# A change to a kernel

A Trainium2 kernel in Tile for eight cores. Each change is traced through the code before it is run; then its result is given, and at the end why.

## The inputs

From the reference program:

~~~python
kernel_name = 'mk_adj_resnorm_d4_adj_r2_b4bfcc'
~~~

The reference program's inputs, by name, type and shape, before any split over the cores:

~~~text
x: bfloat16 [128, 128, 128]
adj: bfloat16 [128, 128]
L0_gnn_Wg0: bfloat16 [128, 128]
L0_gnn_bg0: bfloat16 [128]
L0_gnn_Wg1: bfloat16 [128, 128]
L0_gnn_bg1: bfloat16 [128]
L0_gnn_Wih: bfloat16 [4, 512, 128]
L0_gnn_Whh: bfloat16 [4, 512, 128]
L0_gnn_bih: bfloat16 [4, 512]
L0_gnn_bhh: bfloat16 [4, 512]
L1_gnn_W: bfloat16 [128, 384]
L2_gnn_W1: bfloat16 [256, 128]
L2_gnn_b1: bfloat16 [256]
L2_gnn_g1: bfloat16 [256]
L2_gnn_be1: bfloat16 [256]
L2_gnn_W2: bfloat16 [128, 256]
L2_gnn_b2: bfloat16 [128]
L2_gnn_g2: bfloat16 [128]
L2_gnn_be2: bfloat16 [128]
L3_gnn_W: bfloat16 [3, 128, 128]
L3_gnn_bias: bfloat16 [128]
~~~

## The kernel

This version passes the check below.

~~~python
from contextlib import ExitStack
from concourse import mybir
from concourse.libnrt import CoreAddress
from concourse.replica_groups import get_dma_mask_from_physical, logical_to_physical_core_id
bf = mybir.dt.bfloat16
f32 = mybir.dt.float32
A = mybir.ActivationFunctionType
O = mybir.AluOpType
X = mybir.AxisListType.X
GROUPS = [list(range(8))]
EPS = 1e-5
NEG = -1e30
def input_shard_spec():
    return {"x": (("core_a", "core_b", "hbm"), None, None)}
def kernel(tc, ins, outs):
    nc = tc.nc
    ins = {k: v[tuple(slice(None) for _ in v.shape)] for k, v in ins.items()}
    V, S, G, T = nc.vector, nc.scalar, nc.gpsimd, nc.tensor
    pid = nc.partition_id()
    class Late:
        def __init__(self, eng):
            self.eng, self.anchor = eng, None
        def __getattr__(self, name):
            def call(*a, **k):
                i = getattr(self.eng, name)(*a, **k)
                if self.anchor is not None:
                    info = mybir.DependencyInfo(mybir.DependencyClass.NoSync, mybir.DependencyReason.DATA)
                    tc.add_manual_dep(i.ins, self.anchor.ins.name, info, reason="prefer the critical path")
                return i
            return call
    LV, LG = Late(nc.vector), Late(nc.gpsimd)
    with (
        ExitStack() as stack,
        tc.sbuf_pool(name="const", bufs=1) as cp,
        tc.sbuf_pool(name="work", bufs=2) as wp,
        tc.sbuf_pool(name="lp", bufs=1) as lp,
        tc.psum_pool(name="pg", bufs=4) as pgp,
        tc.psum_pool(name="pl", bufs=1) as plp,
    ):
        def pgt(dt=f32, n=512):
            return pgp.tile([128, n], dt, name="pg", tag="pg")
        def plt(k, dt=f32, n=512):
            return plp.tile([128, n], dt, name=f"pl{k}", tag=f"pl{k}")
        turn = [0]
        def pla(dt=f32, n=512):
            turn[0] += 1
            return plt(turn[0] % 4, dt, n)
        def misc(dt=f32, n=512):
            turn[0] += 1
            return pgt(dt, n) if turn[0] % 2 else plt(turn[0] // 2 % 4, dt, n)
        adj = cp.tile([128, 128], bf, name="adj")
        nc.sync.dma_start(out=adj[:], in_=ins["adj"])
        x = cp.tile([128, 16, 128], bf, name="x")
        def load_x(eng, q):
            eng.dma_start(
                out=x[:, 4 * q : 4 * q + 4, :], in_=ins["x"][4 * q : 4 * q + 4].rearrange("b t d -> t b d")
            )
        load_x(nc.sync, 0)
        S.preload_act_table(A.Exp)
        wg = cp.tile([128, 2, 128], bf, name="wg")
        bg = cp.tile([128, 2, 128], bf, name="bg")
        V.memset(bg[:], 0.0)
        nc.scalar.dma_start(out=wg[:, 0, :], in_=ins["L0_gnn_Wg0"])
        nc.scalar.dma_start(out=bg[0:1, 0, :], in_=ins["L0_gnn_bg0"].unsqueeze(0))
        nc.scalar.dma_start(out=wg[:, 1, :], in_=ins["L0_gnn_Wg1"])
        nc.scalar.dma_start(out=bg[0:1, 1, :], in_=ins["L0_gnn_bg1"].unsqueeze(0))
        wih_d = ins["L0_gnn_Wih"].rearrange("p r h -> (p r) h")
        whh_d = ins["L0_gnn_Whh"].rearrange("p r h -> (p r) h")
        wi1 = cp.tile([128, 4, 128], bf, name="wi1")
        nc.sync.dma_start(out=wi1[:], in_=wih_d[0:512, :].rearrange("(u k) h -> u k h", k=4))
        load_x(nc.sync, 1)
        wih = cp.tile([128, 12, 128], bf, name="wih")
        whh = cp.tile([128, 12, 128], bf, name="whh")
        nc.sync.dma_start(out=wih[:], in_=wih_d[512:2048, :].rearrange("(u k) h -> u k h", k=12))
        load_x(nc.sync, 2)
        nc.sync.dma_start(out=whh[:], in_=whh_d[512:2048, :].rearrange("(u k) h -> u k h", k=12))
        load_x(nc.sync, 3)
        wqkv = cp.tile([128, 384], bf, name="wqkv")
        nc.sync.dma_start(out=wqkv[:], in_=ins["L1_gnn_W"])
        w1 = cp.tile([128, 2, 128], bf, name="w1")
        nc.sync.dma_start(out=w1[:], in_=ins["L2_gnn_W1"].rearrange("(a c) d -> c a d", c=128))
        w2 = cp.tile([128, 256], bf, name="w2")
        nc.sync.dma_start(out=w2[:], in_=ins["L2_gnn_W2"])
        w3 = cp.tile([128, 3, 128], bf, name="w3")
        nc.sync.dma_start(out=w3[:], in_=ins["L3_gnn_W"].rearrange("k f o -> f k o"))
        bnp = cp.tile([6, 128], bf, name="bnp")
        nc.sync.dma_start(out=bnp[0:2, :], in_=ins["L2_gnn_g1"].rearrange("(a c) -> a c", c=128))
        nc.sync.dma_start(out=bnp[2:4, :], in_=ins["L2_gnn_be1"].rearrange("(a c) -> a c", c=128))
        nc.sync.dma_start(out=bnp[4:5, :], in_=ins["L2_gnn_g2"].unsqueeze(0))
        nc.sync.dma_start(out=bnp[5:6, :], in_=ins["L2_gnn_be2"].unsqueeze(0))
        b3 = cp.tile([1, 128], bf, name="b3")
        nc.sync.dma_start(out=b3[:], in_=ins["L3_gnn_bias"].unsqueeze(0))
        ident = cp.tile([128, 128], bf, name="ident")
        G.memset(ident[:], 0.0)
        G.affine_select(out=ident[:], in_=ident[:], compare_op=O.not_equal, fill=1.0, base=0, pattern=[[-1, 128]], channel_multiplier=1)
        onec = cp.tile([128, 1], bf, name="onec")
        V.memset(onec[:], 1.0)
        nhalf = cp.tile([128, 16], f32, name="nhalf")
        V.memset(nhalf[:], -0.5)
        bl = cp.tile([8, 4, 128], bf, name="bl")
        G.dma_start(out=bl[0:4, :, :], in_=ins["L0_gnn_bih"].rearrange("p (g u) -> g p u", u=128))
        G.dma_start(out=bl[4:8, :, :], in_=ins["L0_gnn_bhh"].rearrange("p (g u) -> g p u", u=128))
        ind = cp.tile([128, 4], bf, name="ind")
        V.memset(ind[:], 0.0)
        for half, bases in ((slice(0, 2), (1, 5)), (slice(2, 4), (0, 4))):
            for base in bases:
                G.affine_select(out=ind[:, half], in_=ind[:, half], compare_op=O.not_equal, fill=1.0, base=base, pattern=[[2, 2]], channel_multiplier=-1)
        GATE = [1, 3, 0, 2]
        adjT = cp.tile([128, 128], bf, name="adjT")
        pt = pgt(bf, 1024)
        T.transpose(pt[:, 0:128], adj[:], ident[:])
        V.tensor_copy(adjT[:], pt[:, 0:128])
        rs = cp.tile([128, 128], bf, name="rs")
        V.memset(rs[:], 0.0)
        pr = pgt()
        T.matmul(pr[0:1, 0:128], onec[:], adjT[:], start=True, stop=True)
        V.tensor_copy(rs[0:1, :], pr[0:1, 0:128])
        def rep4(ap):
            return ap.unsqueeze(1).to_broadcast([128, 4, 128])
        def v4(ap):
            return ap.rearrange("p (a b) -> p a b", b=128)
        hT = [cp.tile([128, 4, 128], bf, name=f"hT{k}") for k in range(4)]
        xm = cp.tile([128, 16], f32, name="xm")
        xc = cp.tile([128, 16, 128], bf, name="xc")
        def gcn(q):
            ks = slice(4 * q, 4 * q + 4)
            p0 = pgt()
            for b in range(4):
                T.matmul(p0[:, b * 128 : (b + 1) * 128], x[:, 4 * q + b, :], adjT[:], start=(b == 0), stop=(b == 3))
            a0 = wp.tile([128, 512], bf, name="a0")
            V.tensor_copy(a0[:], p0[:])
            V.tensor_reduce(xm[:, ks], x[:, ks, :], X, O.add)
            G.tensor_scalar(xm[:, ks], xm[:, ks], -1.0 / 128, None, O.mult)
            G.tensor_tensor(xc[:, ks, :], x[:, ks, :], xm[:, ks].unsqueeze(2).to_broadcast([128, 4, 128]), O.add)
            yield
            p1 = pgt()
            T.matmul(v4(p1[:]), rs[:], rep4(bg[:, 0, :]), start=True, stop=False)
            for b in range(4):
                T.matmul(p1[:, b * 128 : (b + 1) * 128], a0[:, b * 128 : (b + 1) * 128], wg[:, 0, :], start=False, stop=(b == 3))
            h1 = wp.tile([128, 512], bf, name="h1")
            S.activation(h1[:], p1[:], A.Relu)
            yield
            p2 = pgt()
            for b in range(4):
                T.matmul(p2[:, b * 128 : (b + 1) * 128], h1[:, b * 128 : (b + 1) * 128], adjT[:], start=(b == 0), stop=(b == 3))
            a1 = wp.tile([128, 512], bf, name="a1")
            V.tensor_copy(a1[:], p2[:])
            yield
            p3 = pgt()
            T.matmul(v4(p3[:]), bg[:, 1, :], rep4(rs[:]), start=True, stop=False)
            T.matmul(p3[:], wg[:, 1, :], a1[:], start=False, stop=True)
            S.activation(hT[q][:].rearrange("p a b -> p (a b)"), p3[:], A.Relu)
            yield
        wi1T = cp.tile([128, 4, 128], bf, name="wi1T")
        wihT = cp.tile([128, 12, 128], bf, name="wihT")
        whhT = cp.tile([128, 12, 128], bf, name="whhT")
        def prep1():
            V.tensor_scalar(blg[0:8, :, :], bl[:], gsc[:], None, O.mult)
            p = pgt(bf, 1024)
            for k in range(4):
                T.transpose(p[:, k * 128 : (k + 1) * 128], wi1[:, k, :], ident[:])
            S.copy(wi1T[:].rearrange("p a b -> p (a b)").rearrange("p (u k) -> p k u", k=4), p[:, 0:512].rearrange("p (a b) -> p a b", b=128))
            V.tensor_scalar(wi1T[:, 2, :], wi1T[:, 2, :], 2.0, None, O.mult)
        blg = cp.tile([128, 4, 128], bf, name="blg")
        V.memset(blg[:], 0.0)
        gsc = cp.tile([8, 1], f32, name="gsc")
        V.memset(gsc[:], 1.0)
        for base in (-2, -6):
            G.affine_select(out=gsc[:], in_=gsc[:], compare_op=O.not_equal, fill=2.0, base=base, pattern=[[0, 1]], channel_multiplier=1)
        def prep2():
            for dst, src in ((wihT, wih), (whhT, whh)):
                dv = dst[:].rearrange("p a b -> p (a b)").rearrange("p (u k) -> p k u", k=12)
                for k0 in (0, 8):
                    n = min(8, 12 - k0)
                    p = pgt(bf, 1024)
                    for j in range(n):
                        T.transpose(p[:, j * 128 : (j + 1) * 128], src[:, k0 + j, :], ident[:])
                    (S.copy if dst is wihT else V.tensor_copy)(dv[:, k0 : k0 + n, :], p[:, : n * 128].rearrange("p (a b) -> p a b", b=128))
                V.tensor_scalar(dst[:, 2::4, :], dst[:, 2::4, :], 2.0, None, O.mult)
        def ltile(n, name):
            return lp.tile([128, n], bf, name=name, tag=name)
        class Step:
            def __init__(self, q, p, s, prev):
                self.q, self.p, self.s, self.prev = q, p, s, prev
                self.nw = 128 // p
                self.n = 4 * self.nw
                self.xin = hT[q][:, :, s : s + p * (self.nw - 1) + 1 : p]
                order = list(range(0 if s else 1, 4))
                per = 512 // self.n
                self.groups = [order[j : j + per] for j in range(0, len(order), per)]
            def x(self):
                n, p, s = self.n, self.p, self.s
                self.ps = []
                for j, slots in enumerate(self.groups):
                    ps = plt(self.q) if j == 0 else pgt()
                    self.ps.append(ps)
                    k0, m = slots[0], len(slots)
                    T.matmul(ps[:, : m * n].rearrange("p (m n) -> p m n", n=n), blg[:, p - 1, :], ind[:, k0 : k0 + m].unsqueeze(2).to_broadcast([128, m, n]), start=True, stop=False, skip_group_check=True)
                    for k, sl in enumerate(slots):
                        w = wi1T[:, GATE[sl], :] if p == 1 else wihT[:, (p - 2) * 4 + GATE[sl], :]
                        o = ps[:, k * n : k * n + n].rearrange("p (a b) -> p a b", b=self.nw)
                        T.matmul(o, w, self.xin, start=False, stop=(s == 0), skip_group_check=True)
            def h(self):
                q, n, p, s = self.q, self.n, self.p, self.s
                self.gt = wp.tile([128, 4 * n], bf, name=f"gt{q}", tag=f"gt{q}")
                for ps, slots in zip(self.ps, self.groups):
                    k0, m = slots[0], len(slots)
                    if s:
                        for k, sl in enumerate(slots):
                            T.matmul(ps[:, k * n : k * n + n], whhT[:, (p - 2) * 4 + GATE[sl], :], self.prev.hs[:, :n], start=False, stop=True, skip_group_check=True)
                    S.activation(self.gt[:, k0 * n : (k0 + m) * n], ps[:, : m * n], A.Tanh, scale=0.5)
            def gate(self, k):
                return self.gt[:, k * self.n : (k + 1) * self.n]
            def sig(self):
                sg = self.gt[:, (0 if self.s else self.n) : 3 * self.n]
                V.tensor_scalar(sg, sg, 0.5, 0.5, O.mult, O.add)
            def products(self):
                q, n = self.q, self.n
                self.cc = wp.tile([128, n], bf, name=f"C{q}", tag=f"C{q}")
                if self.s == 0:
                    V.tensor_tensor(self.cc[:], self.gate(2), self.gate(3), O.mult)
                    return
                self.u = lp.tile([128, n], bf, name=f"u{q}", tag=f"u{q}")
                self.w = lp.tile([128, n], bf, name=f"w{q}", tag=f"w{q}")
                V.tensor_tensor(self.u[:], self.gate(0), self.prev.cc[:], O.mult)
                V.tensor_tensor(self.w[:], self.gate(2), self.gate(3), O.mult)
            def c(self):
                if self.s:
                    V.tensor_tensor(self.cc[:], self.u[:], self.w[:], O.add)
            def tanh(self):
                q, n = self.q, self.n
                self.tc = wp.tile([128, n], bf, name=f"tc{q}", tag=f"tc{q}")
                S.activation(self.tc[:], self.cc[:], A.Tanh)
            def o(self):
                q, n = self.q, self.n
                if self.s < self.p - 1:
                    self.hs = wp.tile([128, n], bf, name=f"hs{q}", tag=f"hs{q}")
                    V.tensor_tensor(self.hs[:], self.gate(1), self.tc[:], O.mult)
                else:
                    win = lambda a: a.rearrange("p (a b) -> p a b", b=self.nw)
                    V.tensor_tensor(self.xin, win(self.gate(1)), win(self.tc[:]), O.mult)
        cen = cp.tile([128, 128], bf, name="cen")
        mask = cp.tile([128, 128], bf, name="mask")
        maskT = cp.tile([128, 128], bf, name="maskT")
        sel = cp.tile([128, 4, 128], bf, name="sel")
        nm = [cp.tile([128, 128], bf, name=f"nm{k}") for k in range(2)]
        vaug = [cp.tile([128, 4, 4, 33], bf, name=f"vaug{k}") for k in range(4)]
        def prep_attn():
            G.tensor_scalar(cen[:], ident[:], -1.0 / 128, None, O.add)
            yield
            for m, a in ((mask, adj), (maskT, adjT)):
                G.tensor_scalar(m[:], a[:], 0.0, NEG, O.is_equal, O.mult)
                yield
            sel4 = cp.tile([128, 4], bf, name="sel4")
            G.memset(sel4[:], 0.0)
            yield
            for h in range(4):
                G.affine_select(out=sel4[:], in_=sel4[:], compare_op=O.not_equal, fill=1.0, base=-32 * h, pattern=[[-1, 4]], channel_multiplier=1)
                yield
            G.tensor_copy(sel[:], sel4[:].unsqueeze(2).to_broadcast([128, 4, 128]))
            yield
            for k in range(2):
                G.memset(nm[k][:], 0.0)
                yield
            for k in range(4):
                G.memset(vaug[k][:].rearrange("p a b c -> p (a b) c")[:, :, 32:33], 1.0)
                yield
        epst = cp.tile([128, 1], f32, name="epst")
        V.memset(epst[:], EPS)
        def rsqrt(var, n, scale, name):
            ln = wp.tile([128, n], f32, name="ln", tag="ln" + name)
            S.activation(ln[:], var, A.Ln, bias=epst[:], scale=scale)
            rstd = wp.tile([128, n], f32, name="rstd", tag="rstd" + name)
            S.activation(rstd[:], ln[:], A.Exp, scale=-0.5)
            return rstd
        def rstd_of_centered(src4, name):
            ms = wp.tile([128, 4, 2], f32, name="ms", tag="ms" + name)
            st = wp.tile([128, 2, 6], f32, name="st", tag="st" + name)
            for b in (1, 3):
                V.bn_stats(st[:, b // 2, :], src4[:, b, :])
            for b in (1, 3):
                V.bn_aggr(ms[:, b, :], st[:, b // 2, :])
            for b in (0, 2):
                junk = wp.tile([128, 128], bf, name="junk", tag="junk" + name)
                S.activation(junk[:], src4[:, b, :], A.Square, scale=128.0**-0.5, accum_out=ms[:, b, 1:2])
            return rsqrt(ms[:, :, 1], 4, 1.0, name)
        def ln_stats(src4, name):
            st = wp.tile([128, 4, 6], f32, name="st", tag="st" + name)
            mv = wp.tile([128, 4, 2], f32, name="mv", tag="mv" + name)
            for b in range(4):
                V.bn_stats(st[:, b, :], src4[:, b, :])
            for b in range(4):
                V.bn_aggr(mv[:, b, :], st[:, b, :])
            return mv, rsqrt(mv[:, :, 1], 4, 1.0, name)
        x2 = cp.tile([128, 16, 128], bf, name="x2")
        aT = cp.tile([128, 16, 128], bf, name="aT")
        st1 = cp.tile([128, 2, 4, 6], f32, name="st1")
        def attn(q):
            P, Q = misc, lambda k, *a: misc(*a)
            qs = slice(4 * q, 4 * q + 4)
            py = Q(0)
            T.matmul(v4(py[:]), ident[:], xc[:, qs, :], start=True, stop=False)
            for b in range(4):
                T.matmul(py[:, b * 128 : (b + 1) * 128], hT[q][:, b, :], cen[:], start=False, stop=(b == 3))
            py4 = v4(py[:])
            rstd = rstd_of_centered(py4, "1")
            yield
            x1 = wp.tile([128, 4, 128], bf, name="x1", tag=f"x1_{q}")
            V.tensor_tensor(x1[:], py4, rstd[:].unsqueeze(2).to_broadcast([128, 4, 128]), O.mult)
            yield
            px = Q(1, bf, 1024)
            for b in range(4):
                T.transpose(px[:, b * 128 : (b + 1) * 128], x1[:, b, :], ident[:])
            x1T = wp.tile([128, 512], bf, name="x1T")
            S.copy(x1T[:], px[:, 0:512])
            yield
            qk = []
            for j in range(2):
                pq = Q(j)
                T.matmul(pq[:], wqkv[:, j * 128 : (j + 1) * 128], x1T[:], start=True, stop=True)
                qt = wp.tile([128, 512], bf, name="qk", tag=f"qk{j}")
                S.copy(qt[:], pq[:])
                qk.append(qt)
            pv = Q(0)
            for b in range(4):
                T.matmul(pv[:, b * 128 : (b + 1) * 128], x1T[:, b * 128 : (b + 1) * 128], wqkv[:, 256:384], start=(b == 0), stop=(b == 3))
            va = vaug[q]
            S.copy(va[:].rearrange("p a b c -> p (a b) c")[:, :, 0:32], pv[:].rearrange("p (a c) -> p a c", c=32))
            yield
            def scores(heads, m4, l, r, more):
                ps = [P() for _ in heads]
                for k in range(len(heads)):
                    T.matmul(v4(ps[k][:]), ident[:], rep4(m4[:]), start=True, stop=False, skip_group_check=True)
                for b in range(4):
                    bs = slice(b * 128, (b + 1) * 128)
                    for k, h in enumerate(heads):
                        hr = slice(32 * h, 32 * h + 32)
                        T.matmul(ps[k][:, bs], l[hr, bs], r[hr, bs], start=False, stop=not more, skip_group_check=True)
                return ps
            nmq = nm[q % 2]
            for heads in ((0, 1), (2, 3)):
                for h, ps in zip(heads, scores(heads, mask, qk[0], qk[1], False)):
                    V.tensor_reduce(nmq[:, 32 * h : 32 * h + 4], v4(ps[:]), X, O.max, negate=True)
                yield
            pn = Q(1, bf, 1024)
            T.transpose(pn[:, 0:128], nmq[:], ident[:])
            nt = wp.tile([128, 128], bf, name="nt")
            V.tensor_copy(nt[:], pn[:, 0:128])
            yield
            pT = [None] * 4
            for heads in ((0, 1), (2, 3)):
                pss = scores(heads, maskT, qk[1], qk[0], True)
                for b in range(4):
                    bs = slice(b * 128, (b + 1) * 128)
                    for h, ps in zip(heads, pss):
                        hr = slice(32 * h, 32 * h + 32)
                        T.matmul(ps[:, bs], sel[hr, b, :], nt[hr, :], start=False, stop=True, skip_group_check=True)
                for h, ps in zip(heads, pss):
                    pT[h] = wp.tile([128, 512], bf, name="pT", tag=f"pT{h}")
                    S.activation(pT[h][:], ps[:], A.Exp, scale=32.0**-0.5)
                yield
            y2 = wp.tile([128, 4, 128], bf, name="y2")
            for bp in range(2):
                po = Q(bp)
                for bb in range(2):
                    b = bp * 2 + bb
                    for h in range(4):
                        o0 = (bb * 4 + h) * 33
                        T.matmul(po[:, o0 : o0 + 33], pT[h][:, b * 128 : (b + 1) * 128], va[:, b, h, :], start=(bb == 0 and h == 0), stop=(bb == 1 and h == 3))
                pov = po[:, 0:264].rearrange("p (a c) -> p a c", c=33)
                rc = wp.tile([128, 8], f32, name="rc")
                V.reciprocal(rc[:], pov[:, :, 32])
                at = wp.tile([128, 8, 32], bf, name="at")
                V.tensor_tensor(at[:], pov[:, :, 0:32], rc[:].unsqueeze(2).to_broadcast([128, 8, 32]), O.mult)
                (V if q == 3 else G).tensor_tensor(
                    y2[:, 2 * bp : 2 * bp + 2, :].rearrange("p a b -> p (a b)"),
                    at[:].rearrange("p a b -> p (a b)"),
                    x1[:, 2 * bp : 2 * bp + 2, :].rearrange("p a b -> p (a b)"),
                    O.add,
                )
            yield
            mv, rstd = ln_stats(y2[:], "2")
            nms = wp.tile([128, 4], f32, name="nms")
            V.scalar_tensor_tensor(nms[:], mv[:, :, 0], -1.0, rstd[:], O.mult, O.mult)
            yield
            for b in range(4):
                if b % 2:
                    S.activation(x2[:, 4 * q + b, :], y2[:, b, :], A.Identity, bias=nms[:, b : b + 1], scale=rstd[:, b : b + 1])
                else:
                    (V if q == 3 else G).tensor_scalar(x2[:, 4 * q + b, :], y2[:, b, :], mv[:, b, 0:1], rstd[:, b : b + 1], O.subtract, O.mult)
            yield
            pg = Q(0)
            for b in range(4):
                T.matmul(pg[:, b * 128 : (b + 1) * 128], x2[:, 4 * q + b, :], ahT[:], start=(b == 0), stop=(b == 3))
            aq = aT[:, 4 * q : 4 * q + 4, :].rearrange("p a b -> p (a b)")
            S.copy(aq, pg[:])
            yield
            for hf in range(2):
                pz = Q(1 - hf)
                T.matmul(pz[:], w1T[:, hf * 128 : (hf + 1) * 128], aq, start=True, stop=True)
                V.bn_stats(st1[:, hf, q, :], pz[:])
            yield
        an = cp.tile([128, 128], f32, name="an")
        anT = cp.tile([128, 128], f32, name="anT")
        ad = cp.tile([128, 128], f32, name="ad")
        dg = cp.tile([128, 4], f32, name="dg")
        deg = cp.tile([128, 1], f32, name="deg")
        deg2 = cp.tile([128, 1], f32, name="deg2")
        dinv = cp.tile([128, 1], f32, name="dinv")
        t1 = cp.tile([128, 128], bf, name="t1")
        ahT = cp.tile([128, 128], bf, name="ahT")
        w1T = cp.tile([128, 256], bf, name="w1T")
        w2T = cp.tile([128, 2, 128], bf, name="w2T")
        bnc = cp.tile([128, 6], f32, name="bnc")
        a3 = cp.tile([128, 3, 128], bf, name="a3")
        w3m = cp.tile([128, 3], f32, name="w3m")
        w3c = cp.tile([128, 3, 128], bf, name="w3c")
        b3m = cp.tile([1, 1], f32, name="b3m")
        b3c = cp.tile([128, 128], bf, name="b3c")
        ones = cp.tile([128, 128], bf, name="ones")
        perm = cp.tile([128, 4, 128], bf, name="perm")
        def prep_l23():
            G.tensor_tensor(an[:], adj[:], ident[:], O.add)
            yield
            G.tensor_tensor(anT[:], adjT[:], ident[:], O.add)
            yield
            G.tensor_tensor(ad[:], adj[:], ident[:], O.mult)
            yield
            V.reduce_sum(dg[:, 0:1], an[:], axis=X)
            yield
            V.reduce_sum(dg[:, 1:2], anT[:], axis=X)
            yield
            V.reduce_sum(dg[:, 2:3], ad[:], axis=X)
            yield
            G.tensor_tensor(deg[:], dg[:, 0:1], dg[:, 1:2], O.add)
            yield
            G.tensor_tensor(deg2[:], deg[:], dg[:, 2:3], O.subtract)
            yield
            G.tensor_scalar(deg2[:], deg2[:], -1.0, None, O.add)
            yield
            G.tensor_tensor(dinv[:], deg2[:], nhalf[:, 0:1], O.pow)
            yield
            G.tensor_scalar(t1[:], an[:], dinv[:], None, O.mult)
            yield
            pa = pgt(bf, 1024)
            T.transpose(pa[:, 0:128], t1[:], ident[:])
            V.tensor_scalar(ahT[:], pa[:, 0:128], dinv[:], None, O.mult)
            yield
            pw = pgt(bf, 1024)
            T.transpose(pw[:, 0:128], w1[:, 0, :], ident[:])
            T.transpose(pw[:, 128:256], w1[:, 1, :], ident[:])
            T.transpose(pw[:, 256:384], w2[:, 0:128], ident[:])
            T.transpose(pw[:, 384:512], w2[:, 128:256], ident[:])
            V.tensor_copy(w1T[:], pw[:, 0:256])
            yield
            V.tensor_copy(w2T[:].rearrange("p a b -> p (a b)"), pw[:, 256:512])
            yield
            pn = pgt(bf, 1024)
            T.transpose(pn[:, 0:6], bnp[:], ident[0:6, 0:6])
            V.tensor_copy(bnc[:], pn[:, 0:6])
            yield
            G.tensor_tensor(a3[:, 0, :], adjT[:], ident[:], O.mult)
            yield
            G.affine_select(out=a3[:, 1, :], in_=adjT[:], compare_op=O.is_gt, fill=0.0, base=0, pattern=[[-1, 128]], channel_multiplier=1)
            yield
            G.affine_select(out=a3[:, 2, :], in_=adjT[:], compare_op=O.is_gt, fill=0.0, base=0, pattern=[[1, 128]], channel_multiplier=-1)
            yield
            V.tensor_reduce(w3m[:], w3[:], X, O.add)
            yield
            G.tensor_scalar(w3m[:], w3m[:], -1.0 / 128, None, O.mult)
            yield
            G.tensor_tensor(w3c[:], w3[:], w3m[:].unsqueeze(2).to_broadcast([128, 3, 128]), O.add)
            yield
            V.tensor_reduce(b3m[:], b3[:], X, O.add)
            yield
            G.tensor_scalar(b3m[:], b3m[:], -1.0 / 128, None, O.mult)
            yield
            G.memset(b3c[:], 0.0)
            yield
            G.tensor_scalar(b3c[0:1, :], b3[:], b3m[:], None, O.add)
            yield
            G.memset(ones[:], 1.0)
            yield
            G.memset(perm[:], 0.0)
            yield
            for r in range(2):
                for s in range(2):
                    G.tensor_copy(perm[:, 2 * r + s, 64 * s : 64 * s + 64], ident[:, r::2])
                    yield
        def emit(run, starts, period):
            order = [(t + k * period, k) for k in range(len(run)) for t in starts]
            for _, k in sorted(order):
                next(run[k])
        ET = mybir.EngineType
        with tc.manual_schedule(engines={ET.PE, ET.Activation, ET.DVE, ET.Pool}):
            steps = []
            last = [None] * 4
            for p in range(1, 5):
                for st in range(p):
                    for q in range(4):
                        last[q] = Step(q, p, st, last[q])
                        steps.append(last[q])
            extra = [g for f in (prep_attn, prep_l23) for g in (f(),)]
            def fill():
                while extra:
                    try:
                        next(extra[0])
                        return
                    except StopIteration:
                        extra.pop(0)
            N = len(steps)
            run = [gcn(q) for q in range(4)]
            def slot(t):
                if 0 <= t - 3 < N:
                    steps[t - 3].o()
                if 0 <= t - 1 < N:
                    steps[t - 1].sig()
                if 0 <= t - 2 < N:
                    steps[t - 2].c()
                if 0 <= t - 1 < N:
                    steps[t - 1].products()
                if t < N:
                    if steps[t].s == 0:
                        steps[t].x()
                    steps[t].h()
                if 0 <= t - 2 < N:
                    steps[t - 2].tanh()
                if t + 3 < N and steps[t + 3].s:
                    steps[t + 3].x()
                if t >= 8:
                    fill()
                    fill()
            first = [0, 0, prep1, 1, 0, 1, 0, 2, 1, "slot", 2, 1, 3, "slot", 2, prep2, 3, 2, "slot", 3, 3, "slot"]
            t = 0
            for f in first:
                if f == "slot":
                    slot(t)
                    t += 1
                elif isinstance(f, int):
                    next(run[f])
                else:
                    f()
            for t in range(t, N + 4):
                slot(t)
            while extra:
                fill()
            S.preload_act_table_set("natural_log_exp_and_others")
        emit([attn(q) for q in range(4)], [0, 1.8, 2.6, 3.8, 5.3, 6.8, 8.3, 8.8, 10, 11.5, 13.6, 15.2, 16.5, 17.5], 6.5)
        every = [cp.tile([128, 8, 512], bf, name=f"every{q}") for q in range(4)]
        rcvs = [cp.tile([128, 8, 4], f32, name="rcv1"), cp.tile([128, 8, 2], f32, name="rcv2")]
        cc = stack.enter_context(tc.collective(replica_groups=GROUPS, shared_outs=[t[:] for t in every + rcvs], sems=6))
        def exchange(k, dst, src):
            inc = cc.remote_dma_broadcast_einops(dst, src, remote_sem=cc.sems[k], repeat="R p f -> S p R f")
            cc.wait_inc(cc.sems[k], inc, acquire=[dst])
        def batch_norm(stats, nh, k, gamma, beta):
            mv = cp.tile([128, nh, 2], f32, name=f"bmv{k}")
            for h in range(nh):
                V.bn_aggr(mv[:, h, :], stats[:, h, :, :].rearrange("p a b -> p (a b)"))
            rcv = rcvs[k]
            exchange(4 + k, rcv[:], mv[:].rearrange("p a b -> p (a b)"))
            t = lambda name: cp.tile([128, nh], f32, name=name + str(k))
            sm = cp.tile([128, nh, 2], f32, name=f"sm{k}")
            V.tensor_reduce(sm[:].rearrange("p a b -> p (a b)"), rcv[:].rearrange("p r f -> p f r"), X, O.add)
            sq = t("sq")
            for h in range(nh):
                j = cp.tile([128, 8], f32, name=f"bj{k}{h}")
                V.scalar_tensor_tensor(j[:], rcv[:, :, 2 * h], 1.0, rcv[:, :, 2 * h], O.mult, O.mult, accum_out=sq[:, h : h + 1])
            a, b, ve = t("va"), t("vb"), t("ve")
            V.scalar_tensor_tensor(a[:], sm[:, :, 0], -0.125, sm[:, :, 0], O.mult, O.mult)
            V.tensor_tensor(b[:], sm[:, :, 1], sq[:], O.add)
            V.tensor_tensor(ve[:], a[:], b[:], O.add)
            V.tensor_scalar(ve[:], ve[:], 0.0, None, O.max)
            rs = rsqrt(ve[:], nh, 0.125, f"b{k}")
            sc, bi, m = t("sc"), t("bi"), t("bm")
            V.tensor_tensor(sc[:], rs[:], gamma, O.mult)
            V.scalar_tensor_tensor(m[:], sm[:, :, 0], 0.125, sc[:], O.mult, O.mult)
            V.tensor_tensor(bi[:], beta, m[:], O.subtract)
            nb = t("nb")
            V.tensor_tensor(nb[:], m[:], beta, O.subtract)
            return sc, bi, nb
        sc1, bi1, nb1 = batch_norm(st1, 2, 0, bnc[:, 0:2], bnc[:, 2:4])
        st2 = cp.tile([128, 1, 4, 6], f32, name="st2")
        oT = cp.tile([128, 16, 128], bf, name="oT")
        pos = []
        for q in range(4):
            hb = []
            for hf in range(2):
                pz = pgt()
                T.matmul(pz[:], w1T[:, hf * 128 : (hf + 1) * 128], aT[:, 4 * q : 4 * q + 4, :].rearrange("p a b -> p (a b)"), start=True, stop=True)
                hq = wp.tile([128, 512], bf, name="hq", tag=f"hq{hf}")
                if hf == 0:
                    S.activation(hq[:], pz[:], A.Relu, bias=bi1[:, 0:1], scale=sc1[:, 0:1])
                else:
                    V.tensor_scalar(hq[:], pz[:], sc1[:, 1:2], nb1[:, 1:2], O.mult, O.max)
                hb.append(hq)
            po = plt(q)
            pos.append(po[:])
            for hf in range(2):
                T.matmul(pos[q], w2T[:, hf, :], hb[hf][:], start=(hf == 0), stop=(hf == 1))
            V.bn_stats(st2[:, 0, q, :], pos[q])
        sc2, bi2, nb2 = batch_norm(st2, 1, 1, bnc[:, 4:5], bnc[:, 5:6])
        outb = cp.tile([128, 16, 128], bf, name="outb")
        def l3(q):
            qs = slice(4 * q, 4 * q + 4)
            oq = oT[:, qs, :].rearrange("p a b -> p (a b)")
            if q % 2 == 0:
                S.activation(oq, pos[q], A.Identity, bias=bi2[:], scale=sc2[:])
            else:
                V.tensor_scalar(oq, pos[q], sc2[:], bi2[:], O.mult, O.add)
            yield
            py = pgt()
            T.matmul(v4(py[:]), ident[:], x2[:, qs, :], start=True, stop=False)
            for b in range(4):
                T.matmul(py[:, b * 128 : (b + 1) * 128], oT[:, 4 * q + b, :], cen[:], start=False, stop=(b == 3))
            py4 = v4(py[:])
            rstd = rstd_of_centered(py4, "3")
            yield
            x3 = wp.tile([128, 4, 128], bf, name="x3")
            V.tensor_tensor(x3[:], py4, rstd[:].unsqueeze(2).to_broadcast([128, 4, 128]), O.mult)
            yield
            yk = wp.tile([128, 2, 3, 2, 2, 64], bf, name="yk")
            for a in range(2):
                for s in range(2):
                    pk = pgt()
                    T.matmul(pk[:, 0:384], x3[:, a * 2 + s, :], a3[:].rearrange("p a b -> p (a b)"), start=True, stop=True)
                    eng = S.copy if s == 0 else V.tensor_copy
                    eng(yk[:, a, :, :, s, :], pk[:, 0:384].rearrange("p (k i r) -> p k r i", k=3, r=2))
            yield
            po = plt(q)
            T.matmul(v4(po[:]), ones[:], rep4(b3c[:]), start=True, stop=False, skip_group_check=True)
            po5 = po[:].rearrange("p (a r f) -> p a r f", a=2, r=2)
            x3s = x3[:].rearrange("p (a s) f -> p a s f", s=2)
            for r in range(2):
                for s in range(2):
                    T.matmul(po5[:, :, r, :], perm[:, 2 * r + s, :], x3s[:, :, s, :], start=False, stop=False, skip_group_check=True)
                for a in range(2):
                    for k in range(3):
                        T.matmul(po5[:, a, r, :], yk[:, a, k, r, :, :].rearrange("p s i -> p (s i)"), w3c[:, k, :], start=False, stop=(k == 2), skip_group_check=True)
            po4 = v4(po[:])
            rstd = rstd_of_centered(po4, "4")
            yield
            V.tensor_tensor(outb[:, qs, :], po4, rstd[:].unsqueeze(2).to_broadcast([128, 4, 128]), O.mult)
            yield
        emit([l3(q) for q in range(4)], [0, 0.8, 2.8, 3.6, 6, 8.5], 3.2)
        for arm in tc.SwitchCoreId([ET.Pool]):
            me = arm.logical % 8
            phys = [logical_to_physical_core_id(arm.logical - me + r, arm.node_id_4) for r in range(8)]
            if me == 0:
                total = sum(get_dma_mask_from_physical(phys[r], phys[0]).bit_count() for r in range(1, 8))
                for q in range(4):
                    cc.wait_inc(cc.sems[q], total, acquire=[every[q][:]])
            else:
                dst = CoreAddress.from_physical(phys[0])
                for q in range(4):
                    cc.remote_dma(
                        every[q][:, me, :],
                        outb[:, 4 * q : 4 * q + 4, :].rearrange("p a b -> p (a b)"),
                        remote_sem=cc.sems[q],
                        pid=dst.pnc,
                        routing_id=dst.rid,
                        dma_engine_mask=get_dma_mask_from_physical(phys[me], phys[0]),
                    )
        with tc.If(pid == 0):
            for q in range(4):
                for r in range(8):
                    src = every[q][:, r, :] if r else outb[:, 4 * q : 4 * q + 4, :].rearrange("p a b -> p (a b)")
                    nc.sync.dma_start(
                        out=outs[0][r * 16 + 4 * q : r * 16 + 4 * q + 4, :, :].rearrange("(a s) (i r) f -> (s i) a (r f)", a=2, r=2),
                        in_=src.rearrange("p (a b) -> p a b", b=256),
                    )
~~~

## The check

Each version is built for the chip and then run in the instruction-level simulator with its race detector on. The run must end, and the outputs must be finite and agree with the reference within bounds. A version can fail by a data race, a semaphore race, a deadlock, NaN or inf, wrong values, a read of memory that it has not written, or a refusal by the build. The simulator fills memory that was never written with NaN and refuses most reads of bytes that still belong to an earlier tile. Tile gives a tile its slot at its first write; tiles of one tag take their slots in the order in which the code first writes them, while other ready work may be reordered; a deadlock over slots is found when the kernel is built.

## Change 1, to the kernel above

~~~diff
--- before.py
+++ after.py
@@ -34,6 +34,7 @@
         tc.sbuf_pool(name="const", bufs=1) as cp,
         tc.sbuf_pool(name="work", bufs=2) as wp,
         tc.sbuf_pool(name="lp", bufs=1) as lp,
+        tc.sbuf_pool(name="w4", bufs=4) as w4,
         tc.psum_pool(name="pg", bufs=4) as pgp,
         tc.psum_pool(name="pl", bufs=1) as plp,
     ):
@@ -243,7 +244,7 @@
         mask = cp.tile([128, 128], bf, name="mask")
         maskT = cp.tile([128, 128], bf, name="maskT")
         sel = cp.tile([128, 4, 128], bf, name="sel")
-        nm = [cp.tile([128, 128], bf, name=f"nm{k}") for k in range(2)]
+        nm = [cp.tile([128, 128], bf, name=f"nm{k}") for k in range(4)]
         vaug = [cp.tile([128, 4, 4, 33], bf, name=f"vaug{k}") for k in range(4)]
         def prep_attn():
             G.tensor_scalar(cen[:], ident[:], -1.0 / 128, None, O.add)
@@ -259,7 +260,7 @@
                 yield
             G.tensor_copy(sel[:], sel4[:].unsqueeze(2).to_broadcast([128, 4, 128]))
             yield
-            for k in range(2):
+            for k in range(4):
                 G.memset(nm[k][:], 0.0)
                 yield
             for k in range(4):
@@ -268,14 +269,14 @@
         epst = cp.tile([128, 1], f32, name="epst")
         V.memset(epst[:], EPS)
         def rsqrt(var, n, scale, name):
-            ln = wp.tile([128, n], f32, name="ln", tag="ln" + name)
+            ln = w4.tile([128, n], f32, name="ln", tag="ln" + name)
             S.activation(ln[:], var, A.Ln, bias=epst[:], scale=scale)
-            rstd = wp.tile([128, n], f32, name="rstd", tag="rstd" + name)
+            rstd = w4.tile([128, n], f32, name="rstd", tag="rstd" + name)
             S.activation(rstd[:], ln[:], A.Exp, scale=-0.5)
             return rstd
         def rstd_of_centered(src4, name):
-            ms = wp.tile([128, 4, 2], f32, name="ms", tag="ms" + name)
-            st = wp.tile([128, 2, 6], f32, name="st", tag="st" + name)
+            ms = w4.tile([128, 4, 2], f32, name="ms", tag="ms" + name)
+            st = w4.tile([128, 2, 6], f32, name="st", tag="st" + name)
             for b in (1, 3):
                 V.bn_stats(st[:, b // 2, :], src4[:, b, :])
             for b in (1, 3):
@@ -285,8 +286,8 @@
                 S.activation(junk[:], src4[:, b, :], A.Square, scale=128.0**-0.5, accum_out=ms[:, b, 1:2])
             return rsqrt(ms[:, :, 1], 4, 1.0, name)
         def ln_stats(src4, name):
-            st = wp.tile([128, 4, 6], f32, name="st", tag="st" + name)
-            mv = wp.tile([128, 4, 2], f32, name="mv", tag="mv" + name)
+            st = w4.tile([128, 4, 6], f32, name="st", tag="st" + name)
+            mv = w4.tile([128, 4, 2], f32, name="mv", tag="mv" + name)
             for b in range(4):
                 V.bn_stats(st[:, b, :], src4[:, b, :])
             for b in range(4):
@@ -305,20 +306,20 @@
             py4 = v4(py[:])
             rstd = rstd_of_centered(py4, "1")
             yield
-            x1 = wp.tile([128, 4, 128], bf, name="x1", tag=f"x1_{q}")
+            x1 = lp.tile([128, 4, 128], bf, name="x1", tag=f"x1_{q}")
             V.tensor_tensor(x1[:], py4, rstd[:].unsqueeze(2).to_broadcast([128, 4, 128]), O.mult)
             yield
             px = Q(1, bf, 1024)
             for b in range(4):
                 T.transpose(px[:, b * 128 : (b + 1) * 128], x1[:, b, :], ident[:])
-            x1T = wp.tile([128, 512], bf, name="x1T")
+            x1T = w4.tile([128, 512], bf, name="x1T")
             S.copy(x1T[:], px[:, 0:512])
             yield
             qk = []
             for j in range(2):
                 pq = Q(j)
                 T.matmul(pq[:], wqkv[:, j * 128 : (j + 1) * 128], x1T[:], start=True, stop=True)
-                qt = wp.tile([128, 512], bf, name="qk", tag=f"qk{j}")
+                qt = w4.tile([128, 512], bf, name="qk", tag=f"qk{j}")
                 S.copy(qt[:], pq[:])
                 qk.append(qt)
             pv = Q(0)
@@ -337,14 +338,14 @@
                         hr = slice(32 * h, 32 * h + 32)
                         T.matmul(ps[k][:, bs], l[hr, bs], r[hr, bs], start=False, stop=not more, skip_group_check=True)
                 return ps
-            nmq = nm[q % 2]
+            nmq = nm[q]
             for heads in ((0, 1), (2, 3)):
                 for h, ps in zip(heads, scores(heads, mask, qk[0], qk[1], False)):
                     V.tensor_reduce(nmq[:, 32 * h : 32 * h + 4], v4(ps[:]), X, O.max, negate=True)
                 yield
             pn = Q(1, bf, 1024)
             T.transpose(pn[:, 0:128], nmq[:], ident[:])
-            nt = wp.tile([128, 128], bf, name="nt")
+            nt = w4.tile([128, 128], bf, name="nt")
             V.tensor_copy(nt[:], pn[:, 0:128])
             yield
             pT = [None] * 4
@@ -359,7 +360,7 @@
                     pT[h] = wp.tile([128, 512], bf, name="pT", tag=f"pT{h}")
                     S.activation(pT[h][:], ps[:], A.Exp, scale=32.0**-0.5)
                 yield
-            y2 = wp.tile([128, 4, 128], bf, name="y2")
+            y2 = w4.tile([128, 4, 128], bf, name="y2")
             for bp in range(2):
                 po = Q(bp)
                 for bb in range(2):
@@ -368,9 +369,9 @@
                         o0 = (bb * 4 + h) * 33
                         T.matmul(po[:, o0 : o0 + 33], pT[h][:, b * 128 : (b + 1) * 128], va[:, b, h, :], start=(bb == 0 and h == 0), stop=(bb == 1 and h == 3))
                 pov = po[:, 0:264].rearrange("p (a c) -> p a c", c=33)
-                rc = wp.tile([128, 8], f32, name="rc")
+                rc = w4.tile([128, 8], f32, name="rc")
                 V.reciprocal(rc[:], pov[:, :, 32])
-                at = wp.tile([128, 8, 32], bf, name="at")
+                at = w4.tile([128, 8, 32], bf, name="at")
                 V.tensor_tensor(at[:], pov[:, :, 0:32], rc[:].unsqueeze(2).to_broadcast([128, 8, 32]), O.mult)
                 (V if q == 3 else G).tensor_tensor(
                     y2[:, 2 * bp : 2 * bp + 2, :].rearrange("p a b -> p (a b)"),
@@ -380,7 +381,7 @@
                 )
             yield
             mv, rstd = ln_stats(y2[:], "2")
-            nms = wp.tile([128, 4], f32, name="nms")
+            nms = w4.tile([128, 4], f32, name="nms")
             V.scalar_tensor_tensor(nms[:], mv[:, :, 0], -1.0, rstd[:], O.mult, O.mult)
             yield
             for b in range(4):
@@ -545,7 +546,7 @@
             while extra:
                 fill()
             S.preload_act_table_set("natural_log_exp_and_others")
-        emit([attn(q) for q in range(4)], [0, 1.8, 2.6, 3.8, 5.3, 6.8, 8.3, 8.8, 10, 11.5, 13.6, 15.2, 16.5, 17.5], 6.5)
+        emit([attn(q) for q in range(4)], [0, 1.8, 2.6, 3.8, 5.3, 6.8, 8.3, 8.8, 10, 11.5, 13.6, 15.2, 16.5, 17.5], 3)
         every = [cp.tile([128, 8, 512], bf, name=f"every{q}") for q in range(4)]
         rcvs = [cp.tile([128, 8, 4], f32, name="rcv1"), cp.tile([128, 8, 2], f32, name="rcv2")]
         cc = stack.enter_context(tc.collective(replica_groups=GROUPS, shared_outs=[t[:] for t in every + rcvs], sems=6))
~~~

### Trace

1. The diff, hunk by hunk.
 - A new SBUF pool `w4` with `bufs=4`.
 - `nm` grows from 2 to 4 tiles of [128,128] bf16, and the memset loop goes to `range(4)`.
 - `ln`, `rstd`, `ms`, `st`, `mv` move from `wp` to `w4`, with unchanged tags.
 - `x1` moves from `wp` to `lp` (one slot), tag `x1_{q}`.
 - `x1T`, `qk0`, `qk1`, `nt`, `y2`, `rc`, `at`, `nms` move to `w4`.
 - `nmq = nm[q % 2]` becomes `nm[q]`.
 - The period of `emit` for the four `attn` generators goes from 6.5 to 3.

2. Space, in bytes per partition, with small tiles rounded up to 32.
 - `cp`, inputs through `rs`: 17536. `hT`, `xm`, `xc`: 8256. `wi1T`, `wihT`, `whhT`, `blg`, `gsc`: 8224. `cen`, `mask`, `maskT`, `sel`: 1792. `nm`: 1024. `vaug`: 4 x 1056 = 4224. `sel4`, `epst`: 64. `x2`, `aT`, `st1`: 8384. `an` through `perm`: 6368. `every`: 32768. `rcvs`: 192. Batch-norm scalars: 736. `st2`, `oT`, `outb`: 8288. Sum: 97856.
 - `wp`: `a0`, `h1`, `a1` 6144; `gt` 4 tags x 2 x 4096 = 32768; `C` 8192; `tc` 8192; `hs` (at most n=256) 4096; `junk` 1536; `pT` 8192; `hq` 4096; `x3` 2048; `yk` 6144. Sum: 81408.
 - `lp`: `u` and `w` 8 x 512 = 4096, `x1` 4096. Sum: 8192. `ltile` is never called.
 - `w4`: `x1T` 4096, `qk` 8192, `nt` 1024, `y2` 4096, `at` 2048, `rc` and `nms` 256, statistics tags 1536+384+768+384+128 = 3200. Sum: 22912.
 - Total 210368. The Trainium skill's SBUF page gives 224 KiB minus 16 KiB of descriptor scratch, which is about 208 KiB. About 2.4 KiB remain, so the kernel fits, though narrowly.

3. Is every byte of `nm[2]` and `nm[3]` written before `T.transpose(pn[:, 0:128], nmq[:], ident[:])`? The reductions write only columns `32*h : 32*h+4`. The rest comes from `G.memset(nm[k][:], 0.0)`, now for k = 0..3. The generator is drained by `while extra: fill()` before any `attn` is emitted. All 128 columns are therefore written.

4. The two extra yields shift `fill`. Does that disturb PSUM slots in the manual schedule, where order is fixed?
 - `prep_attn` goes from 15 to 17 yields, and two fills run per slot from t=8, so `prep_l23` moves exactly one slot later.
 - `pa` is its twelfth piece: fill index 28, slot 22. `pw` is index 29, also slot 22. The `w2T` copy and `pn` are in slot 23.
 - Steps 12..23 are p=3, and those with s>0 take one `pg` tile each, because per = 512//168 = 3 gives groups [0,1,2],[3]. Step 25 has s=0, so slot 22 emits no new early `x()`. After h(22), only step 23 holds a `pg` slot.
 - In slot 23, h(23) gives that slot back. p=4 has n=128 and per=4, so it takes no `pg` tile. The peak with `pw` is two of four slots.
 - The shift brings no slot cycle.

5. The period. Piece starts are 0, 1.8, 2.6, 3.8, 5.3, 6.8, 8.3, 8.8, 10, 11.5, 13.6, 15.2, 16.5, 17.5. The yields number 14, matching, so no generator raises StopIteration. Sorting keeps each generator's own pieces in order. A near tie such as 8.3 (q0 piece 6) and 5.3+3 (q1 piece 4) is harmless either way.

6. Which tiles still rotate over fewer than four slots?
 - `pT{h}` has two. Heads 0 and 1 are written at 8.8+3q, heads 2 and 3 at 10+3q, and the last read is at 11.5+3q. For q=0 that is 8.8 to 11.5; q=1 starts at 11.8; q=3 runs 17.8 to 20.5. No lifetime overlaps the next in code order, so two slots suffice.
 - `junk1` has two slots, is written eight times and is never read, so each slot frees as its activation ends.
 - `x1_{q}` has one slot, but each tag is allocated once: four tags, four generators.

7. `w4` tags: `x1T`, `qk0`, `qk1`, `nt`, `y2`, `nms`, `st2`, `mv2`, `ln2`, `rstd2`, `ln1`, `rstd1`, `ms1`, `st1` are allocated four times each and never reused. The l3 tags end in 3 and 4 and are also allocated four times each. `rc` and `at` are allocated eight times; the fifth waits for the q=0 divide and add, which stand earlier in the code and need nothing later.

8. Can PSUM form a cycle under the denser interleave?
 - `misc` sends odd turns to `pg` (four slots) and even turns to `pl0..3` (one slot each): eight banks.
 - The only `attn` PSUM tile read across a yield is `py`, at 0+3q until x1 at 1.8+3q. For q=1 that is 3 to 4.8, with q0's piece 3 (three `misc` tiles) between. For q=3, 9 to 10.8, seven tiles fall between, and none of them wants the `pl` bank that `py` holds; the next request for it comes at 11.3.
 - If that first write is ready before x1, it waits for x1. x1 needs only `py`, `rstd1` and its own `x1_q` slot, all already available, and no later PSUM tile. The block is outside `tc.manual_schedule`, so ready work may go ahead of the blocked tile. The wait resolves.
 - Every other PSUM tile is written and drained inside one piece. `scores` takes two consecutive turns, so one `pg` and one `pl`. Its second use also waits on `pT`, freed by an earlier `po`, whose bank request comes earlier too. No cycle.

9. Accumulation: could interleaving clear another group's written bits? The PSUM page of the Trainium skill says `first_mm` clears a whole bank over its quadrants. Two live tiles never share a bank, so a start flag does not meet another generator's open group.

10. Operands: `lp` and `w4` are SBUF, so Pool reading `at`, `x1`, `y2` and `nms`-related scalars is legal. Shapes, dtypes and start partitions are unchanged. `SwitchCoreId`, the collectives and their semaphores are not touched.

11. Weighing: the riskiest places are the SBUF total, closed by 210368 against about 208 KiB, and `py` holding a `pl` bank while other generators ask for it, closed by `V.tensor_tensor(x1[:], py4, ...)` depending on no later tile. No fault is found; the forecast is a pass, with some doubt left for the thin space margin.

Verdict before the run: it passes the check (chance of passing: 87 in 100).

### Result

The version passed the check.

## Why change 1 passed

A near version deadlocked:

~~~text
concourse.bass_interp.DeadlockException: Deadlock detected!
Tile qk_1479 (needed by I-1480, InstTensorCopy from kernel.py::322) is waiting for a slot of tag 'qk0' of pool 'work' (bufs=2); all of that tag's slots are held by qk_1371, qk_1428.
Tile qk_1483 (needed by I-1484, InstTensorCopy from kernel.py::322) is waiting for a slot of tag 'qk1' of pool 'work' (bufs=2); all of that tag's slots are held by qk_1375, qk_1432.
Tile pl2_1517 (needed by I-1519, InstMatmult from kernel.py::333) is waiting for a slot of tag 'pl2' (without tag= or offset=, a tile's tag is its name) of pool 'pl' (bufs=1); all of that tag's slots are held by pl2_1477.
[cut]
~~~

From that version to this one (the hunks that bear on the fault; 11 others are left out):

~~~diff
--- before.py
+++ after.py
@@ -35,4 +35,5 @@
         tc.sbuf_pool(name="work", bufs=2) as wp,
         tc.sbuf_pool(name="lp", bufs=1) as lp,
+        tc.sbuf_pool(name="w4", bufs=4) as w4,
         tc.psum_pool(name="pg", bufs=4) as pgp,
         tc.psum_pool(name="pl", bufs=1) as plp,
@@ -319,5 +320,5 @@
                 pq = Q(j)
                 T.matmul(pq[:], wqkv[:, j * 128 : (j + 1) * 128], x1T[:], start=True, stop=True)
-                qt = wp.tile([128, 512], bf, name="qk", tag=f"qk{j}")
+                qt = w4.tile([128, 512], bf, name="qk", tag=f"qk{j}")
                 S.copy(qt[:], pq[:])
                 qk.append(qt)
@@ -546,5 +547,5 @@
                 fill()
             S.preload_act_table_set("natural_log_exp_and_others")
-        emit([attn(q) for q in range(4)], [0, 1.8, 2.6, 3.8, 5.3, 6.8, 8.3, 8.8, 10, 11.5, 13.6, 15.2, 16.5, 17.5], 1.5)
+        emit([attn(q) for q in range(4)], [0, 1.8, 2.6, 3.8, 5.3, 6.8, 8.3, 8.8, 10, 11.5, 13.6, 15.2, 16.5, 17.5], 3)
         every = [cp.tile([128, 8, 512], bf, name=f"every{q}") for q in range(4)]
         rcvs = [cp.tile([128, 8, 4], f32, name="rcv1"), cp.tile([128, 8, 2], f32, name="rcv2")]
~~~

The place most easily broken is the tag pair `qk0`/`qk1`. In `attn`, `qk` is written in the piece at 3.8 and last read by `scores(heads, maskT, qk[1], qk[0], True)` in the piece at 10.

At period 3, q=0 needs it from 3.8 to 10, q=1 from 6.8 to 13, and q=2 asks at 9.8. Three are live at once. `qt = w4.tile([128, 512], bf, name="qk", tag=f"qk{j}")` in a pool with `bufs=4` gives each of the four generators its own slot, so no copy out of PSUM waits for one.

The near version had two slots and period 1.5. There q=2 asks at 6.8, while q=0 reads until 10 and q=1 until 11.5. The message shows that: `qk_1479` waits, with `qk_1371` and `qk_1428` (likely q=0 and q=1) holding both slots. Its source bank, likely `pl2_1477`, cannot be drained, and `pl2_1517`, the tile of a later matmul, likely in `scores`, waits for that bank. Tiles of one tag are first written in code order, so q=0's later pieces likely queue behind banks held in this way and never free `qk`; the printed part of the message ends before that link.

The deciding rule comes from the message and the builder's slot order; the build stops, so no chip is reached. Two slots at period 3 were not run. The kernel before the change had two slots at period 6.5: q=1 asks at 10.3, after q=0's last read.

The trace in hindsight. The forecast was right. Step 7 decided it: `qk0` and `qk1` are "allocated four times each and never reused", so no `qk` copy waits on a slot. Step 8 closes the PSUM side, with `py` freed by `x1`. Step 6 closes the `pT` tags that keep two slots.

Step 10 is loose, though its conclusion holds, in "Pool reading `at`, `x1`, `y2` and `nms`-related scalars": `nms` is read only by `S.activation`, as its bias; the Pool form takes `mv` and `rstd`. The other recounted figures hold, among them 210368 bytes in step 2, `pw` at fill index 29 in step 4 and the 14 yields in step 5. The pass settles the doubts about the space margin and a slot cycle at build.

To carry over. When generators are interleaved more tightly, list for each rotating tag the first write and last read of every generator in emission order, and check that the live tiles never exceed `bufs`, above all where the waiting write drains a PSUM bank.
